# A change to a kernel

A Trainium2 kernel in raw Bass. Each change is traced through the code before it is run; then its result is given, and at the end why.

## The reference

~~~python
import numpy as np
import jax
import jax.numpy as jnp
def _softmax(x, axis=-1):
    return jax.nn.softmax(x, axis=axis)
def _gelu(x):
    return jax.nn.gelu(x, approximate=True)
def _silu(x):
    return jax.nn.silu(x)
def _sigmoid(x):
    return jax.nn.sigmoid(x)
def _layernorm(x, axis=-1, eps=1e-5):
    m = jnp.mean(x, axis=axis, keepdims=True)
    v = jnp.var(x, axis=axis, keepdims=True)
    return (x - m) / jnp.sqrt(v + eps)
def _scatter_add(tgt, idx, src, axis=0):
    return tgt.at[idx].add(src)
def _segment_sum(src, seg, n):
    return jax.ops.segment_sum(src, seg, n)
kernel_name = 'mk_adj_resnorm_d2_adj_128_f85322'
def setup_inputs(seed: int = 0):
    np.random.seed(seed)
    _w = jnp.asarray
    def _rec_inputs():
        import jax
        import jax.numpy as jnp
        _gk = jax.random.key(seed)
        x = -0.000929 + 1 * jax.random.normal(jax.random.fold_in(_gk, 1), (8192, 128), jnp.float32)
        _a = jax.random.bernoulli(jax.random.fold_in(_gk, 2), 0.00195312, (8192, 8192))
        _a = jnp.logical_or(_a, jnp.swapaxes(_a, -1, -2))
        _a = jnp.logical_or(_a, jnp.eye(8192, dtype=bool))
        _af = _a.astype(jnp.float32)
        adj = _af
        return x, adj
    x, adj = _rec_inputs()
    def _L0_gnn_setup():
        import jax, jax.numpy as jnp
        import numpy as np
        N, EMB, HID = (8192, 128, 128)
        key = jax.random.key(seed)
        k1, k2, k3, k4, k5, k6, k7, k8 = jax.random.split(key, 8)
        inlayer = jax.random.normal(k1, (N, EMB), dtype=jnp.float32)
        inlayer2 = jax.random.normal(k2, (N, 2 * EMB), dtype=jnp.float32)
        adj_mat = jax.random.randint(k3, (N, N), 0, 2).astype(jnp.float32)
        W1 = jax.random.normal(k4, (HID, 2 * EMB), dtype=jnp.float32) / np.sqrt(2 * EMB)
        w2 = jax.random.normal(k5, (HID,), dtype=jnp.float32) / np.sqrt(HID)
        b2 = jax.random.normal(k6, (), dtype=jnp.float32) * 0.01
        w3 = jax.random.normal(k7, (HID,), dtype=jnp.float32) / np.sqrt(HID)
        b3 = jax.random.normal(k8, (), dtype=jnp.float32) * 0.01
        return {'inlayer': inlayer, 'inlayer2': inlayer2, 'adj_mat': adj_mat, 'W1': W1, 'w2': w2, 'b2': b2, 'w3': w3, 'b3': b3}
    _L0_gnn_all = _L0_gnn_setup()
    _L0_gnn_in = {k: v for k, v in _L0_gnn_all.items() if k in ('inlayer2', 'W1', 'w2', 'b2', 'w3', 'b3', )}
    del _L0_gnn_all
    def _L1_gnn_setup():
        import jax, jax.numpy as jnp
        import numpy as np
        N = 8192
        D = 128
        EDGE_P = 0.005
        key = jax.random.key(seed)
        kx, ka, kb = jax.random.split(key, 3)
        x = jax.random.normal(kx, (N, D), dtype=jnp.float32)
        adj = (jax.random.uniform(ka, (N, N)) < EDGE_P).astype(jnp.float32)
        adj = jnp.maximum(adj, jnp.eye(N, dtype=jnp.float32))
        beta = jax.random.uniform(kb, (1,), dtype=jnp.float32)
        return {'x': x, 'adj': adj, 'beta': beta}
    _L1_gnn_all = _L1_gnn_setup()
    _L1_gnn_in = {k: v for k, v in _L1_gnn_all.items() if k in ('beta', )}
    del _L1_gnn_all
    return {
        "x": x,
        "adj": adj,
        "L0_gnn_inlayer2": _L0_gnn_in["inlayer2"],
        "L0_gnn_W1": _L0_gnn_in["W1"],
        "L0_gnn_w2": _L0_gnn_in["w2"],
        "L0_gnn_b2": _L0_gnn_in["b2"],
        "L0_gnn_w3": _L0_gnn_in["w3"],
        "L0_gnn_b3": _L0_gnn_in["b3"],
        "L1_gnn_beta": _L1_gnn_in["beta"],
    }
def reference(x, adj, L0_gnn_inlayer2, L0_gnn_W1, L0_gnn_w2, L0_gnn_b2, L0_gnn_w3, L0_gnn_b3, L1_gnn_beta):
    import jax
    import jax.numpy as jnp
    def _L0_gnn_ref(inlayer, inlayer2, adj_mat, W1, w2, b2, w3, b3):
        import jax, jax.numpy as jnp
        import numpy as np
        N, EMB, HID = (8192, 128, 128)
        in_fts = jnp.einsum('ne,he->nh', inlayer2, W1)
        f1 = in_fts @ w2 + b2
        f2 = in_fts @ w3 + b3
        logits = f1[:, None] + f2[None, :]
        logits = adj_mat * logits
        bias_mat = -1000000000.0 * (1.0 - (adj_mat > 0).astype(jnp.float32))
        coefs = jax.nn.softmax(jax.nn.leaky_relu(logits, 0.01) + bias_mat, axis=1)
        vals = coefs @ inlayer
        return vals
    def _L1_gnn_ref(x, adj, beta):
        import jax, jax.numpy as jnp
        import numpy as np
        N = 8192
        D = 128
        EDGE_P = 0.005
        norm2 = jnp.linalg.norm(x, axis=1, keepdims=True)
        cos = beta[0] * (x @ x.T) / (norm2 @ norm2.T + 1e-07)
        masked = cos + (1.0 - adj) * -1000000000.0
        P = jax.nn.softmax(masked, axis=1)
        return P @ x
    x = _layernorm(x + _L0_gnn_ref(x, L0_gnn_inlayer2, adj, L0_gnn_W1, L0_gnn_w2, L0_gnn_b2, L0_gnn_w3, L0_gnn_b3), axis=-1)
    x = _layernorm(x + _L1_gnn_ref(x, adj, L1_gnn_beta), axis=-1)
    return x
_drawn_inputs = setup_inputs
def setup_inputs(seed=0):
    import zlib
    import numpy as np
    out = dict(_drawn_inputs(seed))
    spreads = {}
    factors = {}
    for name, (base, spread) in spreads.items():
        noise = np.random.default_rng([zlib.crc32(name.encode()), seed]).standard_normal(out[name].shape)
        drawn = base * np.exp(spread * noise) if base else spread * noise
        out[name] = jnp.asarray(drawn.astype(out[name].dtype))
    for name, factor in factors.items():
        out[name] = (out[name] * factor).astype(out[name].dtype)
    return out
~~~

## The kernel

This version passes the check below. Parts that the changes do not touch are left out, as marked.

~~~python
from contextlib import ExitStack
import numpy as np
import concourse.bass as bass
from concourse import mybir
F32 = mybir.dt.float32
BF16 = mybir.dt.bfloat16
F16 = mybir.dt.float16
U16 = mybir.dt.uint16
U8 = mybir.dt.uint8
ALU = mybir.AluOpType
ACT = mybir.ActivationFunctionType
AX_X = mybir.AxisListType.X
ds = bass.ds
P = 128
N = 8192
D = 128
E2 = 256
JT = N // P
BLK = 512
NB = N // BLK
TB = BLK // P
GJ = 2
NG = JT // GJ
GW = GJ * BLK
CJ = 16
NC = JT // CJ
CG = CJ // GJ
BITS = 16
WPT = P // BITS
WB = BLK // BITS
SJ = 4
NS = JT // SJ
XA = D + 1
M0 = 4 * XA
M1 = 264
ONE = 7
HI = 8
LO = HI + D
M1N = M1 - ONE
PC = 8
SLOPE = 0.01
EPS = 1e-5
COS_EPS = 1e-7
BIG = 2.0 ** 100
TINY = 2.0 ** -100
XS = 32.0
MR = 4
AHEAD = 4
E0 = 12
E1 = 7
def wait(eng, sem, value):
    if isinstance(value, int) and value <= 0:
        return
    eng.wait_ge(sem, value)
def build_program(nc, x, adj, in2, w1, w2, b2, w3, b3, beta, ident_d, powers_d, out):
# ... lines 56 to 58 left out
    adj_rows = adj.rearrange("(b p t) c -> b p t c", p=P, t=TB)
    f1_dram = nc.dram_tensor("f1_scratch", (JT, P), F32, kind="Internal").ap()
    f1_blocks = f1_dram.rearrange("(b t) p -> b (t p)", t=TB)
    xs_dram = nc.dram_tensor("x1_scratch", (N, 4 * D), F16, kind="Internal").ap()
    xs_rows = xs_dram.rearrange("(t p) d -> p t d", p=P)
    with ExitStack() as whole:
        def keep(name, shape, dtype):
            return whole.enter_context(nc.sbuf_tensor(name, shape, dtype))
# ... lines 67 to 72 left out
        with ExitStack() as first:
            def sb(name, shape, dtype):
                return first.enter_context(nc.sbuf_tensor(name, shape, dtype))
            t = dict(
# ... lines 77 to 82 left out
                words=first.enter_context(nc.psum_tensor("words", [P, 2, 512], F32)),
                s_adj=[first.enter_context(nc.semaphore(name)) for name in ("s_adj_a", "s_adj_b")],
                s_read=first.enter_context(nc.semaphore("s_read")),
                s_bits=first.enter_context(nc.semaphore("s_bits")),
# ... lines 87 to 93 left out
def load_adj(nc, sp, t, adj_rows, b, c):
    s = c % 2
    wait(sp, t["s_read"], b * NS + (c - 1))
    sp.dma_start(t["stage"][:, s * TB * SJ * P:(s + 1) * TB * SJ * P].rearrange("p (t c) -> p t c", t=TB),
                 adj_rows[b, :, :, c * SJ * P:(c + 1) * SJ * P]).then_inc(t["s_adj"][s], 16)
# ... lines 99 to 111 left out
def take_words(nc, act, t, bits, b, c):
    act.wait_ge(t["s_read"], (b * NC + c + 1) * (NS // NC))
    nc.scalar.activation(
        bits[:, ds((b * NC + c) * CJ * WB, CJ * WB)].rearrange("p (j g t) -> p j g t", t=TB, g=WPT),
        t["words"][:, c % 2, :].rearrange("p (j t g) -> p j g t", t=TB, g=WPT), ACT.Copy).then_inc(t["s_bits"], 1)
def prepare(nc, adj_rows, bits, x_rows, in2_rows, w1, w2, b2, w3, b3, beta, ident_d, powers_d, f1_dram,
            ident16, ones16, mhalf, beta_scale, beta_shift, t):
    mov, f2big, alpha, gamma = t["mov"], t["f2big"], t["alpha"], t["gamma"]
    tiny_hi, tiny_lo = t["tiny_hi"], t["tiny_lo"]
    STEPS = JT // PC
    with ExitStack() as ctx:
        def sb(name, shape, dtype):
            return ctx.enter_context(nc.sbuf_tensor(name, shape, dtype))
        def sem(name):
            return ctx.enter_context(nc.semaphore(name))
# ... lines 127 to 153 left out
        ps_v = ctx.enter_context(nc.psum_tensor("ps_v", [P, 2 * E2], F32))
        ps_c = ctx.enter_context(nc.psum_tensor("ps_c", [P, 512], F32))
        ps_f = ctx.enter_context(nc.psum_tensor("ps_f", [P, 512], F32))
        ps_m = ctx.enter_context(nc.psum_tensor("ps_m", [P, 512], F32))
        ps_s = ctx.enter_context(nc.psum_tensor("ps_s", [P, 512], F32))
# ... lines 159 to 175 left out
        s_hi = sem("s_hi")
# ... lines 177 to 181 left out
        def _(sp):
            loads = [(ident[:, :], ident_d), (powers32[:, :], powers_d), (w1_sb[:, :], w1),
                     (w_col[:, 0:1], w2.rearrange("(h o) -> h o", o=1)),
                     (w_col[:, 1:2], w3.rearrange("(h o) -> h o", o=1)),
                     (row3[:, 0:1], b2), (row3[:, 1:2], b3),
                     (row3[:, 2:3], beta.rearrange("(a b) -> a b", a=1))]
            for dst, src in loads:
                sp.dma_start(dst, src).then_inc(s_const, 16)
            for c in range(NS):
                if 2 <= c < STEPS:
                    sp.wait_ge(s_f, c + 1)
                load_adj(nc, sp, t, adj_rows, 0, c)
            for c in range(2):
                load_adj(nc, sp, t, adj_rows, 1, c)
            sp.wait_ge(s_f1sb, 1)
            sp.dma_start(f1_dram, f1t[:, :]).then_inc(s_f1out, 16)
            sp.wait_ge(s_f1out, 16)
        @block.tensor
        def _(pe):
            pe.wait_ge(s_ones, 3)
            pe.wait_ge(s_rep, 2)
            pe.wait_ge(s_const, 16 * 8)
            for w in range(2):
                mm = nc.tensor.matmul(ps_v[:, w * E2:(w + 1) * E2], w_rep[:, w, :], w1_sb[:, :], start=True, stop=True)
            mm = nc.tensor.matmul(ps_c[:, 0:3], ones32[0:1, :], row3[:, :], start=True, stop=True)
            mm.then_inc(s_v, 1)
            nc.tensor.matmul(ps_f[:, 0:1], ones32[0:1, :], ones32[0:1, 0:1], start=True, stop=True).then_inc(s_cs, 2)
            for load in range(STEPS):
                pack_load(nc, pe, t, 0, load)
            pe.wait_ge(s_mx, 1)
            nc.tensor.transpose(ps_m[0:1, 0:P], mx[:, :], ident[:, :]).then_inc(s_mrow, 1)
            pe.wait_ge(s_mx, 2)
            nc.tensor.matmul(ps_m[:, P:P + 1], ones32[0:1, :], mx_one[:, :], start=True, stop=True,
                             skip_group_check=True).then_inc(s_mrow, 1)
            pe.wait_ge(s_chain, 3)
            nc.tensor.transpose(ps_f[0:JT, 0:P], f1[:, :], ident[:, :]).then_inc(s_f1t, 1)
            for k in range(STEPS):
                pack_load(nc, pe, t, 0, NS - STEPS + k)
                pe.wait_ge(s_xin[k % 2], (k // 2 + 1) * 16)
                pe.wait_ge(s_wx, k * 2 + 2)
                for j in range(PC):
                    mm = nc.tensor.matmul(ps_s[0:1, 0:XA], ones32[:, 0:1], x_ring[:, k % 2, j, :],
                                          start=False, stop=False, skip_group_check=True)
                mm.then_inc(s_cs, 1)
        @block.gpsimd
        def _(pool):
            nc.gpsimd.memset(mhalf[:, :], -0.5)
            for k in range(STEPS):
                pool.wait_ge(s_f, k + 1)
                pool.dma_start(in2_ring[:, k % 2, :, :], in2_rows[:, k * PC:(k + 1) * PC, :]).then_inc(s_in2[k % 2], 16)
            for k in range(STEPS):
                pool.wait_ge(s_cs, k + 1)
                pool.dma_start(x_ring[:, k % 2, :, 0:D], x_rows[:, k * PC:(k + 1) * PC, :]).then_inc(s_xin[k % 2], 16)
        @block.scalar
        def _(act):
            act.wait_ge(s_v, 1)
            nc.scalar.activation(v[:, :, :], ps_v[:, :].rearrange("p (w e) -> p w e", w=2), ACT.Copy)
            nc.scalar.activation(cols3[:, :], ps_c[:, 0:3], ACT.Copy).then_inc(s_vsb, 1)
            take_words(nc, act, t, bits, 0, 0)
            take_words(nc, act, t, bits, 0, 1)
            act.wait_ge(s_chain, 1)
            nc.scalar.activation(b_col[:, :], f2[:, :], ACT.Exp)
            nc.scalar.activation(d_col[:, :], f2[:, :], ACT.Exp, scale=SLOPE).then_inc(s_exp, 1)
            act.wait_ge(s_chain, 7)
            nc.scalar.activation(alpha[:, :], za[:, :], ACT.Exp)
            nc.scalar.activation(gamma[:, :], zg[:, :], ACT.Exp).then_inc(s_exp, 1)
            act.wait_ge(s_vsb, 1)
            nc.scalar.activation(beta_scale[:, :], cols3[:, 2:3], ACT.Copy, scale=1.0 / (XS * XS))
            for k in range(STEPS):
                if k == STEPS // 2:
                    take_words(nc, act, t, bits, 0, 2)
                for w in range(2):
                    act.wait_ge(s_wx, k * 2 + w + 1)
                    nc.scalar.activation(mov[:, ds(k * PC, PC), 2 * w * XA:(2 * w + 1) * XA],
                                         wx[:, k % 2, w, :, :], ACT.Copy).then_inc(s_hi, 1)
# ... lines 257 to 259 left out
            def chain(instruction):
                links[0] += 1
                instruction.then_inc(s_chain, 1)
                dve.wait_ge(s_chain, links[0])
# ... lines 264 to 311 left out
            def products(k):
                dve.wait_ge(s_xin[k % 2], (k // 2 + 1) * 16)
                wait(dve, s_lo, 2 * (k - 1))
                for w, factor in enumerate((b_col, d_col)):
                    nc.vector.tensor_tensor(
                        wx[:, k % 2, w, :, :], x_ring[:, k % 2, :, :],
                        factor[:, k * PC:(k + 1) * PC].unsqueeze(2).to_broadcast([P, PC, XA]), ALU.mult).then_inc(s_wx, 1)
            def low_parts(k):
                for w in range(2):
                    dve.wait_ge(s_hi, k * 2 + w + 1)
                    nc.vector.tensor_tensor(
                        mov[:, k * PC:(k + 1) * PC, (2 * w + 1) * XA:(2 * w + 2) * XA], wx[:, k % 2, w, :, :],
                        mov[:, k * PC:(k + 1) * PC, 2 * w * XA:(2 * w + 1) * XA], ALU.subtract).then_inc(s_lo, 1)
# ... lines 325 to 335 left out
def norm_rows(nc, dve, s_step, done, rows, stats, mv, ve):
    def statistics():
        dve.wait_ge(s_step, done)
        for i in range(TB):
            ins = nc.vector.bn_stats(stats[:, i, :], rows[:, i, :])
        ins.then_inc(s_step, 1)
    def moments():
        dve.wait_ge(s_step, done + 1)
        nc.vector.memset(ve[:, :], 0.0)
        for i in range(TB):
            ins = nc.vector.bn_aggr(mv[:, i, :], stats[:, i, :])
        ins.then_inc(s_step, 1)
    def variance():
        dve.wait_ge(s_step, done + 2)
        nc.vector.tensor_scalar(ve[:, :], mv[:, :, 1], EPS, None, ALU.add).then_inc(s_step, 1)
    return statistics, moments, variance
def chunk_words(bits, b, c):
    return bits[:, ds((b * NC + c) * CJ * WB, CJ * WB)].rearrange("p (j w) -> p j w", w=WB)
def layer0(nc, adj_rows, x_rows, f1_blocks, xs_rows, bits, ones16, mhalf, t):
    mov, f2big, alpha, gamma = t["mov"], t["f2big"], t["alpha"], t["gamma"]
    tiny_hi, tiny_lo = t["tiny_hi"], t["tiny_lo"]
    s_bits = t["s_bits"]
    with ExitStack() as ctx:
        def sb(name, shape, dtype):
            return ctx.enter_context(nc.sbuf_tensor(name, shape, dtype))
        def sem(name):
            return ctx.enter_context(nc.semaphore(name))
# ... lines 363 to 369 left out
        part = sb("part0", [P, TB, XA], F32)
        sums = sb("sums0", [P, TB, XA], F32)
        y = sb("y0", [P, TB, D], F32)
        x1 = sb("x1", [P, TB, D], F32)
        x1_out = sb("x1_out", [P, TB, 4 * D], F16)
        inv = sb("inv0", [P, TB], F32)
        stats = sb("stats0", [P, TB, 6], F32)
        mv = sb("mv0", [P, TB, 2], F32)
        ve = sb("ve0", [P, TB], F32)
        rstd = sb("rstd0", [P, TB], F32)
        n2 = sb("n2", [P, TB], F32)
        rnorm = sb("rnorm", [P, TB], F32)
        acc = ctx.enter_context(nc.psum_tensor("acc0", [P, TB, 512], F32))
        mask16 = mask[:, :].bitcast(BF16)
        s_f1row = sem("s_f1row")
        s_f1use = sem("s_f1use")
        s_side = sem("s_side")
        s_mask = sem("s_mask")
# ... lines 388 to 393 left out
        s_step = sem("s_step0")
        s_x = sem("s_x")
        s_pow = sem("s_pow0")
        s_rn = sem("s_rn")
        s_hi = sem("s_hi0")
        s_st = sem("s_st")
        block = ctx.enter_context(nc.Block())
        @block.sync
        def _(sp):
            def load_f1(b):
                wait(sp, s_f1use, b)
                sp.dma_start(f1_next[:, :], f1_blocks[ds(b, 1), :].broadcast_to([P, BLK])).then_inc(s_f1row, 16)
            def load_x(b):
                wait(sp, s_step, (b - 1) * E0 + 2)
                sp.dma_start(x_blk[:, :, :], x_rows[:, ds(b * TB, TB), :]).then_inc(s_x, 16)
            def store_x1(b):
                sp.wait_ge(s_step, (b + 1) * E0)
                sp.dma_start(xs_rows[:, ds(b * TB, TB), :], x1_out[:, :, :]).then_inc(s_st, 16)
            load_f1(0)
            for c in range(2, NS // 2):
                load_adj(nc, sp, t, adj_rows, 1, c)
            load_f1(1)
            load_x(0)
            for c in range(NS // 2, NS):
                load_adj(nc, sp, t, adj_rows, 1, c)
            with sp.Fori(1, NB - 1) as b:
                for c in range(NS):
                    load_adj(nc, sp, t, adj_rows, b + 1, c)
                    if c == NS // 2:
                        load_f1(b + 1)
                    if c == NS - 3:
                        store_x1(b - 1)
                        load_x(b)
            store_x1(NB - 2)
            load_x(NB - 1)
            store_x1(NB - 1)
            sp.wait_ge(s_st, 16 * (NB + 1))
        @block.tensor
        def _(pe):
            def block_sums(b, packs):
                for g in range(NG):
                    pe.wait_ge(s_lower, b * NG + g + 1)
                    for i in range(TB):
                        if g == 0:
                            pe.wait_ge(s_open, b * TB + i + 1)
                            for n, row in enumerate((tiny_hi, tiny_lo)):
                                nc.tensor.matmul(acc[:, i, 0:2 * XA], ones16[0:1, :], row[:, :],
                                                 start=(n == 0), stop=False, skip_group_check=True)
                        for j in range(GJ):
                            for w, weights in enumerate((upper, lower)):
                                for half in range(2):
                                    at = (2 * w + half) * XA
                                    mm = nc.tensor.matmul(
                                        acc[:, i, w * XA:(w + 1) * XA],
                                        weights[:, g % MR, j, i * P:(i + 1) * P],
                                        mov[:, g * GJ + j, at:at + XA],
                                        start=False, stop=False, skip_group_check=True)
                        if g == NG - 1 and i < TB - 1:
                            mm.then_inc(s_tile, 1)
                    mm.then_inc(s_used, 1)
                    if packs and g % 2 == 1:
                        pack_load(nc, pe, t, b + 1, g // 2)
            with pe.Fori(0, NB - 1) as b:
                block_sums(b, True)
            block_sums(NB - 1, False)
        @block.scalar
        def _(act):
            def finish_part(b):
                act.wait_ge(s_open, (b + 1) * TB)
                for i in range(TB):
                    if i < TB - 1:
                        act.wait_ge(s_tile, b * (TB - 1) + i + 1)
                    else:
                        act.wait_ge(s_used, (b + 1) * NG)
                    nc.scalar.activation(part[:, i, :], acc[:, i, XA:2 * XA], ACT.Copy,
                                         scale=gamma[:, ds(b * TB + i, 1)]).then_inc(s_part, 1)
            def finish_x1_high(b):
                act.wait_ge(s_step, b * E0 + 6)
                act.wait_ge(s_st, b * 16 + 16)
                nc.scalar.activation(x1_out[:, :, 0:D], x1[:, :, :], ACT.Copy).then_inc(s_hi, 1)
            def finish_xn_high(b):
                act.wait_ge(s_step, b * E0 + 10)
                nc.scalar.activation(x1_out[:, :, 2 * D:3 * D], y[:, :, :], ACT.Copy).then_inc(s_hi, 1)
            def block_sides(b, finish, packs):
                act.wait_ge(s_f1row, (b + 1) * 16)
                wait(act, s_side, b * NG)
                nc.scalar.activation(f1_row[:, :], f1_next[:, :], ACT.Copy).then_inc(s_f1use, 1)
                act.wait_ge(s_f1use, b + 1)
                for g in range(NG):
                    wait(act, s_upper, b * NG + g - 1)
                    for j in range(GJ):
                        jt = g * GJ + j
                        ins = nc.scalar.activation(side[:, g % 2, j * BLK:(j + 1) * BLK], f1_row[:, :], ACT.Relu,
                                                   bias=f2big[:, jt:jt + 1], scale=BIG)
                    ins.then_inc(s_side, 1)
                    if g == CG - 1:
                        take_words(nc, act, t, bits, b, NC - 1)
                    elif packs and g % CG == CG - 1:
                        take_words(nc, act, t, bits, b + 1, g // CG - 1)
                    if finish:
                        if g == 1:
                            finish_part(b - 1)
                        if g == 11:
                            finish_x1_high(b - 1)
                        if g == 15:
                            finish_xn_high(b - 1)
            block_sides(0, False, True)
            with act.Fori(1, NB - 1) as b:
                block_sides(b, True, True)
            block_sides(NB - 1, True, False)
            finish_part(NB - 1)
            finish_x1_high(NB - 1)
            finish_xn_high(NB - 1)
        @block.gpsimd
        def _(pool):
            with pool.Fori(0, NB) as b:
                pool.wait_ge(s_step, b * E0 + 5)
                nc.gpsimd.tensor_tensor(rstd[:, :], ve[:, :], mhalf[:, :], ALU.pow).then_inc(s_pow, 1)
                pool.wait_ge(s_step, b * E0 + 9)
                nc.gpsimd.tensor_tensor(rnorm[:, :], n2[:, :], mhalf[:, :], ALU.pow).then_inc(s_rn, 1)
        @block.vector
        def _(dve):
            def spread(b, c):
                wait(dve, s_lower, b * NG + c * CG)
                dve.wait_ge(s_bits, b * NC + c + 1)
                source = chunk_words(bits, b, c)
                target = mask[:, :].rearrange("p (j k w) -> p j k w", k=BITS, w=WB)
                for k in range(BITS):
                    shift, op = (14 - k, ALU.logical_shift_left) if k < 15 else (1, ALU.logical_shift_right)
                    ins = nc.vector.tensor_scalar(target[:, :, k, :], source, shift, 0x4000, op, ALU.bitwise_and)
                ins.then_inc(s_mask, 1)
            def make_upper(b, g):
                m = (g % CG) * GW
                dve.wait_ge(s_side, b * NG + g + 1)
                if g % CG == 0:
                    dve.wait_ge(s_mask, b * NC + g // CG + 1)
                wait(dve, s_used, b * NG + g + 1 - MR)
                nc.vector.tensor_tensor(upper[:, g % MR, :, :].rearrange("p j i -> p (j i)"), side[:, g % 2, :],
                                        mask16[:, m:m + GW], ALU.min).then_inc(s_upper, 1)
            def make_lower(b, g):
                m = (g % CG) * GW
                dve.wait_ge(s_upper, b * NG + g + 1)
                nc.vector.tensor_tensor(lower[:, g % MR, :, :].rearrange("p j i -> p (j i)"), mask16[:, m:m + GW],
                                        upper[:, g % MR, :, :].rearrange("p j i -> p (j i)"),
                                        ALU.subtract).then_inc(s_lower, 1)
            def finish(b):
                base = b * E0
                def gather_sums():
                    for i in range(TB):
                        dve.wait_ge(s_part, b * TB + i + 1)
                        nc.vector.scalar_tensor_tensor(
                            out=sums[:, i, :], in0=acc[:, i, 0:XA], scalar=alpha[:, ds(b * TB + i, 1)],
                            in1=part[:, i, :], op0=ALU.mult, op1=ALU.add).then_inc(s_open, 1)
                def invert():
                    dve.wait_ge(s_open, (b + 2) * TB)
                    nc.vector.reciprocal(inv[:, :], sums[:, :, D]).then_inc(s_step, 1)
                def residual():
                    dve.wait_ge(s_step, base + 1)
                    dve.wait_ge(s_x, (b + 1) * 16)
                    for i in range(TB):
                        ins = nc.vector.scalar_tensor_tensor(
                            out=y[:, i, :], in0=sums[:, i, 0:D], scalar=inv[:, i:i + 1], in1=x_blk[:, i, :],
                            op0=ALU.mult, op1=ALU.add)
                    ins.then_inc(s_step, 1)
                statistics, moments, variance = norm_rows(nc, dve, s_step, base + 2, y, stats, mv, ve)
                def scale_rows():
                    dve.wait_ge(s_pow, b + 1)
                    for i in range(TB):
                        ins = nc.vector.tensor_scalar(x1[:, i, :], y[:, i, :], mv[:, i, 0:1], rstd[:, i:i + 1],
                                                      ALU.subtract, ALU.mult)
                    ins.then_inc(s_step, 1)
                def norm_a():
                    nc.vector.tensor_tensor(n2[:, :], rstd[:, :], rstd[:, :], ALU.mult).then_inc(s_step, 1)
                def norm_b():
                    dve.wait_ge(s_step, base + 7)
                    nc.vector.tensor_tensor(n2[:, :], n2[:, :], mv[:, :, 1], ALU.mult).then_inc(s_step, 1)
                def norm_c():
                    dve.wait_ge(s_step, base + 8)
                    nc.vector.tensor_scalar(n2[:, :], n2[:, :], float(D), COS_EPS, ALU.mult, ALU.add)\
                        .then_inc(s_step, 1)
                def normed_rows():
                    dve.wait_ge(s_rn, b + 1)
                    for i in range(TB):
                        ins = nc.vector.tensor_scalar(y[:, i, :], x1[:, i, :], rnorm[:, i:i + 1], XS,
                                                      ALU.mult, ALU.mult)
                    ins.then_inc(s_step, 1)
                def x1_low():
                    dve.wait_ge(s_hi, b * 2 + 1)
                    nc.vector.tensor_tensor(x1_out[:, :, D:2 * D], x1[:, :, :], x1_out[:, :, 0:D],
                                            ALU.subtract).then_inc(s_step, 1)
                def xn_low():
                    dve.wait_ge(s_hi, b * 2 + 2)
                    nc.vector.tensor_tensor(x1_out[:, :, 3 * D:4 * D], y[:, :, :], x1_out[:, :, 2 * D:3 * D],
                                            ALU.subtract).then_inc(s_step, 1)
                return {1: gather_sums, 2: invert, 3: residual, 4: statistics, 5: moments, 6: variance,
                        8: scale_rows, 9: norm_a, 10: norm_b, 11: norm_c, 13: normed_rows, 14: x1_low, 18: xn_low}
            def block_masks(b, steps):
                for g in range(NG):
                    if g % CG == 0:
                        spread(b, g // CG)
                    make_upper(b, g)
                    if g % CG:
                        make_lower(b, g - 1)
                    if g % CG == CG - 1:
                        make_lower(b, g)
                    if g in steps:
                        steps[g]()
            nc.vector.memset(inv[:, :], 0.0).then_inc(s_open, TB)
            nc.vector.memset(n2[:, :], 0.0).then_inc(s_st, 16)
            block_masks(0, {})
            with dve.Fori(1, NB) as b:
# ... lines 605 to 607 left out
def layer1(nc, xs_rows, out_rows, bits, ident16, ones16, mhalf, beta_scale, beta_shift):
    TT = 4
    TL = 2 * TT
    LS = 4
    with ExitStack() as ctx:
        def sb(name, shape, dtype):
            return ctx.enter_context(nc.sbuf_tensor(name, shape, dtype))
        def sem(name):
            return ctx.enter_context(nc.semaphore(name))
        mov = sb("mov1", [P, JT, M1], F16)
        xnt = sb("xnt", [P, 2, N], F16)
        mask = sb("mask1", [P, CJ * BLK // 2], U16)
        exps = sb("exps", [P, 2, GW], F32)
        wts = sb("wts", [P, MR * GW], F32)
# ... lines 622 to 626 left out
        sums = sb("sums1", [P, TB, XA], F32)
        inv = sb("inv1", [P, TB], F32)
        y = sb("y1", [P, TB, D], F32)
        result = sb("result", [P, TB, D], F32)
        stats = sb("stats1", [P, TB, 6], F32)
        mv = sb("mv1", [P, TB, 2], F32)
        ve = sb("ve1", [P, TB], F32)
        rstd = sb("rstd1", [P, TB], F32)
        acc = ctx.enter_context(nc.psum_tensor("acc1", [P, TB, 512], F32))
        scores = ctx.enter_context(nc.psum_tensor("scores", [P, 2, GJ, BLK], F32))
        mask8 = mask[:, :].bitcast(U8)
        wts_hi = wts[:, :].bitcast(BF16)
        xn_in = wts[:, :].bitcast(F16).rearrange("p (t d) -> p t d", d=2 * D)
        s_mov = sem("s_mov")
        s_one = sem("s_one")
        s_xn = [sem(f"s_xn_{k}") for k in range(LS)]
# ... lines 643 to 655 left out
        s_open = sem("s_open1")
        s_step = sem("s_step1")
        s_pow = sem("s_pow1")
        s_st = sem("s_st1")
        block = ctx.enter_context(nc.Block())
        @block.sync
        def _(sp):
            for k in range(JT // TL):
                wait(sp, s_turn, 2 * (k - LS + 1))
                at = k % LS * TL
                sp.dma_start(xn_in[:, at:at + TL, :], xs_rows[:, k * TL:(k + 1) * TL, 2 * D:4 * D])\
                    .then_inc(s_xn[k % LS], 16)
            for k in range(JT // PC):
                sp.dma_start(mov[:, k * PC:(k + 1) * PC, HI:M1],
                             xs_rows[:, k * PC:(k + 1) * PC, 0:2 * D]).then_inc(s_mov, 16)
            def store(b):
                sp.wait_ge(s_step, (b + 1) * E1)
                sp.dma_start(out_rows[:, ds(b * TB, TB), :], result[:, :, :]).then_inc(s_st, 16)
            with sp.Fori(0, NB) as b:
                store(b)
            sp.wait_ge(s_st, 16 * (NB + 1))
        @block.tensor
        def _(pe):
            for k in range(JT // TT):
                load = k // 2
                if k % 2 == 0:
                    pe.wait_ge(s_xn[load % LS], (load // LS + 1) * 16)
                wait(pe, s_thi, k - 1)
                wait(pe, s_tlo, k - 1)
                for half in range(2):
                    for i in range(TT):
# ... lines 687 to 692 left out
            def make_scores(b, g, slot, n):
                wait(pe, s_exps, n - 1)
                for j in range(GJ):
                    for m, (left, right) in enumerate(((0, 0), (0, 1), (1, 0))):
                        mm = nc.tensor.matmul(scores[:, slot, j, :],
                                              xnt[:, left, ds((g * GJ + j) * P, P)],
                                              xnt[:, right, ds(b * BLK, BLK)],
                                              start=(m == 0), stop=(m == 2))
                mm.then_inc(s_scores, 1)
# ... lines 702 to 719 left out
                def chunk(c, start, end):
                    for q in range(CG):
                        g = c * CG + q
                        weigh(b, g, q, start and q == 0, end and q == CG - 1)
                        if not end or q < CG - AHEAD:
                            make_scores(b, g + AHEAD, (q + AHEAD) % 2, b * NG + g + AHEAD)
                        elif not last:
                            make_scores(b + 1, q - (CG - AHEAD), (q + AHEAD) % 2, b * NG + g + AHEAD)
# ... lines 728 to 744 left out
        def _(act):
            for k in range(JT // TT):
                act.wait_ge(s_turn, k + 1)
                nc.scalar.activation(xnt[:, 0, k * TT * P:(k + 1) * TT * P], scores[:, k % 2, 0, :],
                                     ACT.Copy).then_inc(s_thi, 1)
            def make_exps(b, g):
                act.wait_ge(s_scores, b * NG + g + 1)
                wait(act, s_wts, b * NG + g - 1)
                nc.scalar.activation(exps[:, g % 2, :], scores[:, g % 2, :, :].rearrange("p j i -> p (j i)"), ACT.Exp,
                                     bias=beta_shift[:, 0:1], scale=beta_scale[:, 0:1]).then_inc(s_exps, 1)
            def finish_part(b):
                act.wait_ge(s_open, (b + 1) * TB)
                for i in range(TB):
                    if i < TB - 1:
                        act.wait_ge(s_tile, b * (TB - 1) + i + 1)
                    else:
                        act.wait_ge(s_used, (b + 1) * NG)
                    nc.scalar.activation(part[:, i, 1:XA], acc[:, i, XA:M1N], ACT.Copy).then_inc(s_part, 1)
            def block_exps(b, finish):
                for g in range(NG):
                    make_exps(b, g)
                    if finish and g == 1:
                        finish_part(b - 1)
            block_exps(0, False)
            with act.Fori(1, NB) as b:
                block_exps(b, True)
            finish_part(NB - 1)
        @block.gpsimd
        def _(pool):
            with pool.Fori(0, NB) as b:
                pool.wait_ge(s_step, b * E1 + 6)
                nc.gpsimd.tensor_tensor(rstd[:, :], ve[:, :], mhalf[:, :], ALU.pow).then_inc(s_pow, 1)
        @block.vector
        def _(dve):
            nc.vector.memset(mov[:, :, ONE:HI], 1.0).then_inc(s_one, 1)
            nc.vector.memset(part[:, :, 0:1], 0.0).then_inc(s_open, TB)
            nc.vector.memset(inv[:, :], 0.0).then_inc(s_st, 16)
            for k in range(JT // TT):
                dve.wait_ge(s_turn, k + 1)
                nc.vector.tensor_copy(xnt[:, 1, k * TT * P:(k + 1) * TT * P], scores[:, k % 2, 1, :]).then_inc(s_tlo, 1)
            dve.wait_ge(s_cs, 1)
            nc.vector.tensor_scalar(tiny32[:, :], acc[0:1, 0, 0:M1N], TINY, None, ALU.mult).then_inc(s_cs, 1)
            dve.wait_ge(s_cs, 2)
            nc.vector.tensor_copy(tiny_hi[:, :], tiny32[:, :]).then_inc(s_cs, 1)
            dve.wait_ge(s_cs, 3)
            nc.vector.tensor_tensor(tiny_lo[:, :], tiny32[:, :], tiny_hi[:, :], ALU.subtract).then_inc(s_tiny, 1)
            def spread(b, c):
                wait(dve, s_wts, b * NG + c * CG)
                source = chunk_words(bits, b, c)
                target = mask[:, :].rearrange("p (j k w) -> p j k w", k=BITS // 2, w=WB)
                for k in range(BITS // 2):
                    ins = nc.vector.tensor_scalar(target[:, :, k, :], source, k, 0x0101,
                                                  ALU.logical_shift_right, ALU.bitwise_and)
                ins.then_inc(s_mask, 1)
            def make_weights(b, g):
                m = (g % CG) * GW
                at = (g % MR) * GW
                dve.wait_ge(s_exps, b * NG + g + 1)
                if g % CG == 0:
                    dve.wait_ge(s_mask, b * NC + g // CG + 1)
                wait(dve, s_used, b * NG + g + 1 - MR)
                rows = "p (j h r) -> p j h r"
                nc.vector.tensor_tensor(wts[:, at:at + GW].rearrange(rows, j=GJ, h=2),
                                        exps[:, g % 2, :].rearrange(rows, j=GJ, h=2),
                                        mask8[:, m:m + GW].rearrange("p (j r h) -> p j h r", j=GJ, h=2),
                                        ALU.mult).then_inc(s_wts, 1)
            def make_low(b, g):
                at = (g % MR) * GW
                dve.wait_ge(s_wts, b * NG + g + 1)
                nc.vector.tensor_tensor(low[:, g % MR, :, :].rearrange("p j i -> p (j i)"), wts[:, at:at + GW],
                                        wts_hi[:, 2 * at + 1:2 * (at + GW):2], ALU.subtract).then_inc(s_low, 1)
            def finish(b):
                base = b * E1
                def gather_sums():
                    for i in range(TB):
                        dve.wait_ge(s_part, b * TB + i + 1)
                        nc.vector.tensor_tensor(sums[:, i, :], acc[:, i, 0:XA], part[:, i, :], ALU.add)\
                            .then_inc(s_open, 1)
                def invert():
                    dve.wait_ge(s_open, (b + 2) * TB)
                    nc.vector.reciprocal(inv[:, :], sums[:, :, 0]).then_inc(s_step, 1)
                def residual_high():
                    dve.wait_ge(s_step, base + 1)
                    for i in range(TB):
                        ins = nc.vector.scalar_tensor_tensor(
                            out=y[:, i, :], in0=sums[:, i, 1:XA], scalar=inv[:, i:i + 1],
                            in1=mov[:, b * TB + i, HI:LO], op0=ALU.mult, op1=ALU.add)
                    ins.then_inc(s_step, 1)
                def residual_low():
                    dve.wait_ge(s_step, base + 2)
                    nc.vector.tensor_tensor(y[:, :, :], y[:, :, :], mov[:, ds(b * TB, TB), LO:M1],
                                            ALU.add).then_inc(s_step, 1)
                statistics, moments, variance = norm_rows(nc, dve, s_step, base + 3, y, stats, mv, ve)
                def scale_rows():
                    dve.wait_ge(s_pow, b + 1)
                    dve.wait_ge(s_st, b * 16 + 16)
                    for i in range(TB):
                        ins = nc.vector.tensor_scalar(result[:, i, :], y[:, i, :], mv[:, i, 0:1], rstd[:, i:i + 1],
                                                      ALU.subtract, ALU.mult)
                    ins.then_inc(s_step, 1)
                return {1: gather_sums, 2: invert, 3: residual_high, 4: residual_low, 5: statistics, 6: moments,
                        7: variance, 9: scale_rows}
            def block_weights(b, steps):
                for g in range(NG):
                    if g % CG == 0:
                        spread(b, g // CG)
                    make_weights(b, g)
                    if g % CG:
                        make_low(b, g - 1)
                    if g % CG == CG - 1:
                        make_low(b, g)
                    if g in steps:
                        steps[g]()
# ... lines 858 to 862 left out
def kernel(**inputs):
# ... lines 864 to 875 left out
    def dram(name):
        a = arrays[name]
        return nc.dram_tensor(name, a.shape, mybir.dt.from_np(a.dtype), kind="ExternalInput").ap()
    aps = [dram("in_" + name) for name in names]
    out = nc.dram_tensor("out", (N, D), F32, kind="ExternalOutput").ap()
# ... lines 881 to 884 left out
~~~

## The check

Each version is built for the chip and then run in the instruction-level simulator with its race detector on. The run must end, and the outputs must be finite and agree with the reference within bounds. A version can fail by a data race, a semaphore race, a deadlock, NaN or inf, wrong values, a read of memory that it has not written, or a refusal by the build. The simulator fills memory that was never written with NaN and refuses most reads of bytes that still belong to an earlier tile.

## Change 1, to the kernel above

~~~diff
--- before.py
+++ after.py
@@ -47,7 +47,8 @@
 MR = 4
 AHEAD = 4
 E0 = 12
-E1 = 7
+E1 = 6
+XR = 3 * D
 def wait(eng, sem, value):
     if isinstance(value, int) and value <= 0:
         return
@@ -59,7 +60,7 @@
     adj_rows = adj.rearrange("(b p t) c -> b p t c", p=P, t=TB)
     f1_dram = nc.dram_tensor("f1_scratch", (JT, P), F32, kind="Internal").ap()
     f1_blocks = f1_dram.rearrange("(b t) p -> b (t p)", t=TB)
-    xs_dram = nc.dram_tensor("x1_scratch", (N, 4 * D), F16, kind="Internal").ap()
+    xs_dram = nc.dram_tensor("x1_scratch", (N, XR), F32, kind="Internal").ap()
     xs_rows = xs_dram.rearrange("(t p) d -> p t d", p=P)
     with ExitStack() as whole:
         def keep(name, shape, dtype):
@@ -370,8 +371,7 @@
         part = sb("part0", [P, TB, XA], F32)
         sums = sb("sums0", [P, TB, XA], F32)
         y = sb("y0", [P, TB, D], F32)
-        x1 = sb("x1", [P, TB, D], F32)
-        x1_out = sb("x1_out", [P, TB, 4 * D], F16)
+        x1_flat = sb("x1_flat", [P, TB * XR], F32)
         inv = sb("inv0", [P, TB], F32)
         stats = sb("stats0", [P, TB, 6], F32)
         mv = sb("mv0", [P, TB, 2], F32)
@@ -381,6 +381,9 @@
         rnorm = sb("rnorm", [P, TB], F32)
         acc = ctx.enter_context(nc.psum_tensor("acc0", [P, TB, 512], F32))
         mask16 = mask[:, :].bitcast(BF16)
+        x1_rows = x1_flat[:, :].rearrange("p (t d) -> p t d", t=TB)
+        x1 = x1_rows[:, :, 0:D]
+        x1_out = x1_flat[:, :].bitcast(F16).rearrange("p (t d) -> p t d", t=TB)
         s_f1row = sem("s_f1row")
         s_f1use = sem("s_f1use")
         s_side = sem("s_side")
@@ -408,7 +411,7 @@
                 sp.dma_start(x_blk[:, :, :], x_rows[:, ds(b * TB, TB), :]).then_inc(s_x, 16)
             def store_x1(b):
                 sp.wait_ge(s_step, (b + 1) * E0)
-                sp.dma_start(xs_rows[:, ds(b * TB, TB), :], x1_out[:, :, :]).then_inc(s_st, 16)
+                sp.dma_start(xs_rows[:, ds(b * TB, TB), :], x1_rows).then_inc(s_st, 16)
             load_f1(0)
             for c in range(2, NS // 2):
                 load_adj(nc, sp, t, adj_rows, 1, c)
@@ -421,9 +424,9 @@
                     load_adj(nc, sp, t, adj_rows, b + 1, c)
                     if c == NS // 2:
                         load_f1(b + 1)
-                    if c == NS - 3:
+                        load_x(b)
+                    if c == NS - 1:
                         store_x1(b - 1)
-                        load_x(b)
             store_x1(NB - 2)
             load_x(NB - 1)
             store_x1(NB - 1)
@@ -469,11 +472,10 @@
                                          scale=gamma[:, ds(b * TB + i, 1)]).then_inc(s_part, 1)
             def finish_x1_high(b):
                 act.wait_ge(s_step, b * E0 + 6)
-                act.wait_ge(s_st, b * 16 + 16)
-                nc.scalar.activation(x1_out[:, :, 0:D], x1[:, :, :], ACT.Copy).then_inc(s_hi, 1)
+                nc.scalar.activation(x1_out[:, :, 2 * D:3 * D], x1, ACT.Copy).then_inc(s_hi, 1)
             def finish_xn_high(b):
                 act.wait_ge(s_step, b * E0 + 10)
-                nc.scalar.activation(x1_out[:, :, 2 * D:3 * D], y[:, :, :], ACT.Copy).then_inc(s_hi, 1)
+                nc.scalar.activation(x1_out[:, :, 4 * D:5 * D], y[:, :, :], ACT.Copy).then_inc(s_hi, 1)
             def block_sides(b, finish, packs):
                 act.wait_ge(s_f1row, (b + 1) * 16)
                 wait(act, s_side, b * NG)
@@ -493,9 +495,9 @@
                     if finish:
                         if g == 1:
                             finish_part(b - 1)
-                        if g == 11:
+                        if g == 18:
                             finish_x1_high(b - 1)
-                        if g == 15:
+                        if g == 26:
                             finish_xn_high(b - 1)
             block_sides(0, False, True)
             with act.Fori(1, NB - 1) as b:
@@ -558,6 +560,7 @@
                 statistics, moments, variance = norm_rows(nc, dve, s_step, base + 2, y, stats, mv, ve)
                 def scale_rows():
                     dve.wait_ge(s_pow, b + 1)
+                    dve.wait_ge(s_st, b * 16 + 16)
                     for i in range(TB):
                         ins = nc.vector.tensor_scalar(x1[:, i, :], y[:, i, :], mv[:, i, 0:1], rstd[:, i:i + 1],
                                                       ALU.subtract, ALU.mult)
@@ -579,14 +582,14 @@
                     ins.then_inc(s_step, 1)
                 def x1_low():
                     dve.wait_ge(s_hi, b * 2 + 1)
-                    nc.vector.tensor_tensor(x1_out[:, :, D:2 * D], x1[:, :, :], x1_out[:, :, 0:D],
+                    nc.vector.tensor_tensor(x1_out[:, :, 3 * D:4 * D], x1, x1_out[:, :, 2 * D:3 * D],
                                             ALU.subtract).then_inc(s_step, 1)
                 def xn_low():
                     dve.wait_ge(s_hi, b * 2 + 2)
-                    nc.vector.tensor_tensor(x1_out[:, :, 3 * D:4 * D], y[:, :, :], x1_out[:, :, 2 * D:3 * D],
+                    nc.vector.tensor_tensor(x1_out[:, :, 5 * D:6 * D], y[:, :, :], x1_out[:, :, 4 * D:5 * D],
                                             ALU.subtract).then_inc(s_step, 1)
-                return {1: gather_sums, 2: invert, 3: residual, 4: statistics, 5: moments, 6: variance,
-                        8: scale_rows, 9: norm_a, 10: norm_b, 11: norm_c, 13: normed_rows, 14: x1_low, 18: xn_low}
+                return {1: gather_sums, 2: invert, 5: residual, 10: statistics, 11: moments, 12: variance,
+                        14: scale_rows, 18: norm_a, 19: norm_b, 20: norm_c, 22: normed_rows, 23: x1_low, 27: xn_low}
             def block_masks(b, steps):
                 for g in range(NG):
                     if g % CG == 0:
@@ -614,7 +617,7 @@
             return ctx.enter_context(nc.sbuf_tensor(name, shape, dtype))
         def sem(name):
             return ctx.enter_context(nc.semaphore(name))
-        mov = sb("mov1", [P, JT, M1], F16)
+        mov_flat = sb("mov1", [P, JT * M1], F16)
         xnt = sb("xnt", [P, 2, N], F16)
         mask = sb("mask1", [P, CJ * BLK // 2], U16)
         exps = sb("exps", [P, 2, GW], F32)
@@ -627,15 +630,20 @@
         sums = sb("sums1", [P, TB, XA], F32)
         inv = sb("inv1", [P, TB], F32)
         y = sb("y1", [P, TB, D], F32)
+        x1_blk = sb("x1_blk", [P, TB * D], F32)
         result = sb("result", [P, TB, D], F32)
         stats = sb("stats1", [P, TB, 6], F32)
         mv = sb("mv1", [P, TB, 2], F32)
         ve = sb("ve1", [P, TB], F32)
         rstd = sb("rstd1", [P, TB], F32)
+        shift = sb("shift", [P, TB], F32)
         acc = ctx.enter_context(nc.psum_tensor("acc1", [P, TB, 512], F32))
         scores = ctx.enter_context(nc.psum_tensor("scores", [P, 2, GJ, BLK], F32))
         mask8 = mask[:, :].bitcast(U8)
         wts_hi = wts[:, :].bitcast(BF16)
+        mov = mov_flat[:, :].rearrange("p (j m) -> p j m", m=M1)
+        mov_rows = mov_flat[:, :].bitcast(F32).rearrange("p (j m) -> p j m", m=M1 // 2)
+        xn_rows = wts[:, :].rearrange("p (t d) -> p t d", d=D)
         xn_in = wts[:, :].bitcast(F16).rearrange("p (t d) -> p t d", d=2 * D)
         s_mov = sem("s_mov")
         s_one = sem("s_one")
@@ -656,6 +664,8 @@
         s_open = sem("s_open1")
         s_step = sem("s_step1")
         s_pow = sem("s_pow1")
+        s_x = sem("s_x1")
+        s_norm = sem("s_norm")
         s_st = sem("s_st1")
         block = ctx.enter_context(nc.Block())
         @block.sync
@@ -663,16 +673,22 @@
             for k in range(JT // TL):
                 wait(sp, s_turn, 2 * (k - LS + 1))
                 at = k % LS * TL
-                sp.dma_start(xn_in[:, at:at + TL, :], xs_rows[:, k * TL:(k + 1) * TL, 2 * D:4 * D])\
+                sp.dma_start(xn_rows[:, at:at + TL, :], xs_rows[:, k * TL:(k + 1) * TL, 2 * D:3 * D])\
                     .then_inc(s_xn[k % LS], 16)
             for k in range(JT // PC):
-                sp.dma_start(mov[:, k * PC:(k + 1) * PC, HI:M1],
-                             xs_rows[:, k * PC:(k + 1) * PC, 0:2 * D]).then_inc(s_mov, 16)
+                sp.dma_start(mov_rows[:, k * PC:(k + 1) * PC, HI // 2:M1 // 2],
+                             xs_rows[:, k * PC:(k + 1) * PC, D:2 * D]).then_inc(s_mov, 16)
+            def load_x1(b):
+                wait(sp, s_step, (b - 1) * E1 + 2)
+                sp.dma_start(x1_blk[:, :].rearrange("p (t d) -> p t d", t=TB), xs_rows[:, ds(b * TB, TB), 0:D]).then_inc(s_x, 16)
             def store(b):
-                sp.wait_ge(s_step, (b + 1) * E1)
+                sp.wait_ge(s_norm, (b + 2) * TB)
                 sp.dma_start(out_rows[:, ds(b * TB, TB), :], result[:, :, :]).then_inc(s_st, 16)
-            with sp.Fori(0, NB) as b:
-                store(b)
+            load_x1(0)
+            with sp.Fori(1, NB) as b:
+                load_x1(b)
+                store(b - 1)
+            store(NB - 1)
             sp.wait_ge(s_st, 16 * (NB + 1))
         @block.tensor
         def _(pe):
@@ -760,25 +776,35 @@
                     else:
                         act.wait_ge(s_used, (b + 1) * NG)
                     nc.scalar.activation(part[:, i, 1:XA], acc[:, i, XA:M1N], ACT.Copy).then_inc(s_part, 1)
+            def finish_norm(b):
+                act.wait_ge(s_step, (b + 1) * E1)
+                act.wait_ge(s_st, b * 16 + 16)
+                for i in range(TB):
+                    nc.scalar.activation(result[:, i, :], y[:, i, :], ACT.Identity, bias=shift[:, i:i + 1],
+                                         scale=rstd[:, i:i + 1]).then_inc(s_norm, 1)
             def block_exps(b, finish):
                 for g in range(NG):
                     make_exps(b, g)
                     if finish and g == 1:
                         finish_part(b - 1)
+                    if finish and g == 18:
+                        finish_norm(b - 1)
             block_exps(0, False)
             with act.Fori(1, NB) as b:
                 block_exps(b, True)
             finish_part(NB - 1)
+            finish_norm(NB - 1)
         @block.gpsimd
         def _(pool):
             with pool.Fori(0, NB) as b:
-                pool.wait_ge(s_step, b * E1 + 6)
+                pool.wait_ge(s_step, b * E1 + 5)
                 nc.gpsimd.tensor_tensor(rstd[:, :], ve[:, :], mhalf[:, :], ALU.pow).then_inc(s_pow, 1)
         @block.vector
         def _(dve):
             nc.vector.memset(mov[:, :, ONE:HI], 1.0).then_inc(s_one, 1)
             nc.vector.memset(part[:, :, 0:1], 0.0).then_inc(s_open, TB)
             nc.vector.memset(inv[:, :], 0.0).then_inc(s_st, 16)
+            nc.vector.memset(ve[:, :], 0.0).then_inc(s_norm, TB)
             for k in range(JT // TT):
                 dve.wait_ge(s_turn, k + 1)
                 nc.vector.tensor_copy(xnt[:, 1, k * TT * P:(k + 1) * TT * P], scores[:, k % 2, 1, :]).then_inc(s_tlo, 1)
@@ -823,27 +849,23 @@
                 def invert():
                     dve.wait_ge(s_open, (b + 2) * TB)
                     nc.vector.reciprocal(inv[:, :], sums[:, :, 0]).then_inc(s_step, 1)
-                def residual_high():
+                def residual():
                     dve.wait_ge(s_step, base + 1)
+                    dve.wait_ge(s_norm, b * TB + TB)
+                    dve.wait_ge(s_x, (b + 1) * 16)
                     for i in range(TB):
                         ins = nc.vector.scalar_tensor_tensor(
                             out=y[:, i, :], in0=sums[:, i, 1:XA], scalar=inv[:, i:i + 1],
-                            in1=mov[:, b * TB + i, HI:LO], op0=ALU.mult, op1=ALU.add)
+                            in1=x1_blk[:, i * D:(i + 1) * D], op0=ALU.mult, op1=ALU.add)
                     ins.then_inc(s_step, 1)
-                def residual_low():
-                    dve.wait_ge(s_step, base + 2)
-                    nc.vector.tensor_tensor(y[:, :, :], y[:, :, :], mov[:, ds(b * TB, TB), LO:M1],
-                                            ALU.add).then_inc(s_step, 1)
-                statistics, moments, variance = norm_rows(nc, dve, s_step, base + 3, y, stats, mv, ve)
-                def scale_rows():
+                statistics, moments, variance = norm_rows(nc, dve, s_step, base + 2, y, stats, mv, ve)
+                def less_mean():
                     dve.wait_ge(s_pow, b + 1)
-                    dve.wait_ge(s_st, b * 16 + 16)
-                    for i in range(TB):
-                        ins = nc.vector.tensor_scalar(result[:, i, :], y[:, i, :], mv[:, i, 0:1], rstd[:, i:i + 1],
-                                                      ALU.subtract, ALU.mult)
-                    ins.then_inc(s_step, 1)
-                return {1: gather_sums, 2: invert, 3: residual_high, 4: residual_low, 5: statistics, 6: moments,
-                        7: variance, 9: scale_rows}
+                    nc.vector.scalar_tensor_tensor(
+                        out=shift[:, :], in0=mv[:, :, 0], scalar=-1.0, in1=rstd[:, :],
+                        op0=ALU.mult, op1=ALU.mult).then_inc(s_step, 1)
+                return {1: gather_sums, 2: invert, 4: residual, 6: statistics, 10: moments, 11: variance,
+                        13: less_mean}
             def block_weights(b, steps):
                 for g in range(NG):
                     if g % CG == 0:
~~~

### Trace

1. Diff, in order.
- E1 goes 7→6; XR=384. `xs_dram` becomes F32 rows of 384.
- Layer 0: `x1` and `x1_out` become views of `x1_flat`. `store_x1` moves to c==15 and `load_x` to c==8. ACT finishes move to g 18 and 26. `scale_rows` gains the `s_st` wait. DVE steps are re-spaced.
- Layer 1: `mov_flat` with F16 and F32 views, `xn_rows`, `x1_blk`, `shift`, `s_x`, `s_norm`. There is a new `load_x1`; `store` waits on `s_norm`; ACT gains `finish_norm`; pool waits on +5; a DVE `ve` memset is added; `residual` and `less_mean` replace three steps.

2. Do the bytes of the new row agree? `x1_flat` holds 4·384 F32 = 6144 B, which equals the old 2048+4096. Per row, F32 0:128 is x1. F16 256:384 and 384:512 (high, low) are F32 128:256. F16 512:640 and 640:768 (xn) are F32 256:384. `x1_low` writes 3D:4D and `xn_low` writes 5D:6D; with the two ACT copies and x1 itself from `scale_rows` the whole 768 halves are written before `store_x1`, so the store reads nothing unwritten.
Layer 1 reads D:2D into `mov_rows` 4:132, which is F16 8:264 (HI:M1); column 7 is the memset of ones. `xn_rows` is 32 rows of 128 F32, the same bytes as `xn_in` with 32 rows of 256 F16. F32 to F32 copies carry no cast, so the sync queue may issue them. Finite F16 pairs never have an all-ones F32 exponent, since 0x7BFF is the largest, so no NaN pattern appears. The map is consistent.

3. Are the views legal? `mov_flat` bitcast F16→F32 widens: 16896 halves give 8448 words, M1//2=132, 64·132=8448. Contiguous and even. The printed lines show only narrowing bitcasts elsewhere; nothing printed refuses this one. `mov[:, :, ONE:HI]` and the PE's reads index a 3-D AP, as `mask16` and `xn_in` are indexed. Lines in weigh that read `mov` are partly left out.

4. Does x1 get overwritten while a store reads it? The old ACT line `act.wait_ge(s_st, b * 16 + 16)` is gone; the same wait is now in `scale_rows`, the first writer of `x1_flat` for block b. ACT's copy waits for step b·12+6, which is that instruction, so the order carries over. Block 0: 16 from the n2 memset. Block 1: 32, needing store 0. Block 15: 256, store 14. Closed. The ACT read of x1 against the next `scale_rows` closes through `x1_low`, which waited for `s_hi`.

5. Layer 0 step count: invert 1, residual 2, statistics 3, moments 4, variance 5, scale 6, norm_a to norm_c 7–9, normed 10, lows 11 and 12. Still E0=12, and the pool's +5 and +9 hold.

6. Can the moved SP lines deadlock? Trip B=1: at c=8 `load_x(1)` waits s_step ≥ 2, residual(0), in DVE block 1 at g=5. By then SP has issued loads 0–8 of block 2. `make_upper(1,5)` needs s_used 34, two groups of PE block 1, and PE first needs load 9 at g=19. No cycle.
At c=15 `load_adj(2,15)` waits for s_read 46, pack 13, PE g=27, which needs lower(27), made in DVE g=28, after `xn_low` at g=27. So `store_x1(0)`, waiting for 12, is met at once or soon, and load 15 is already issued for PE's g=31. (The inside of pack_load is left out.)
`scale_rows(1)` in block 2 at g=14 needs store 0, issued at the end of trip 1. Last: trip 14 issues store 13; after the loop store 14 waits 180, finish(14), in DVE block 15, whose scale needs store 13. Then `load_x(15)` feeds the tail's residual. No cycle.

7. ACT against DVE in layer 0: ACT at g=18 waits for step 6, issued at DVE g=14. DVE g=14 needs side 14 only, already done. DVE g=23 needs s_hi from ACT g=18, which asks only s_upper up to group 16. ACT g=26 wants step 10 from DVE g=22; DVE g=27 needs side 27, issued after ACT's g=26 finish. Orders agree.

8. Layer 1 step count: invert 1, residual 2, statistics 3 (`done`=base+2), moments 4, variance 5, `less_mean` 6. E1=6, pool waits b·6+5. Correct.

9. Is `x1_blk` raced? `load_x1(0)` has wait value −4, skipped. `load_x1(1)` waits 2: residual(0) complete. Residual(b) waits s_x ≥ (b+1)·16, so only one load is in flight per count. Source rows were completed by layer 0's final wait for 16·17. No race.

10. `y`, `shift`, `rstd`, `result` against ACT: `s_norm` starts with TB=4 from the memset; finish_norm(b) adds four. Residual(b) waits 4b+4: b=0 the memset, b=1 eight, finish_norm(0) done; b=15 sixty-four. So `y` is free, and `shift` and `rstd`, written later behind that residual, are free too. `finish_norm(b)` waits s_step (b+1)·6, which follows `less_mean`, which waited for `s_pow`; y, shift and rstd are therefore visible. It also waits s_st 16b+16 before writing `result`; b=1 needs store 0. `store(b)` waits 4(b+2), reached only after finish_norm(b).

11. Can different increments meet one wait? `s_norm`: finish_norm(0) needs s_step 6, behind residual(0), which waited for the memset's four. `s_st`: finish_norm(0) waits for the memset's 16 before any store can start. Both orders are fixed. SP's end waits 16·17 = 16 + 16 stores.

12. Layer 1 liveness: SP runs load 0, then load b, store b−1, then store 15. Load b needs residual(b−1), DVE block b at g=4; store b−1 needs ACT g=18 of block b, which needs `less_mean` at DVE g=13. `make_weights(13)` needs exps 13 and `s_used` through group 9; ACT at g=18 needs weights 16. Residual(b) in block b+1 needs load b, issued before store b−1. No cycle. The tail finish_norm(15) follows finish_part(15).

13. New `ve` memset against the `moments` memset: same engine, and residual(0) waits s_norm, so ordered. `inv` memset to reciprocal: DVE waits `s_cs` and others between, and the reciprocal waits (b+2)·TB on s_open after `gather_sums`, which follows; the wait on s_st was never ahead of it.

14. Operands: Identity with per-partition bias and scale in SBUF is a form the Trainium skill describes, computing func(scale·in+bias): y·rstd − mean·rstd, matching the old result. Identity and Copy-like functions sit in every table set by that account. `less_mean` has SBUF F32 [P,4] inputs, −1·mean·rstd. Space grows by 2 KiB plus a small tile in layer 1, whose larger tiles total roughly 183 KB against about 208 KiB.

15. Weighing. No fault found. The riskiest new access is ACT's read of `y` and `shift` beside the next residual, closed by `dve.wait_ge(s_norm, b * TB + TB)`. The other residual risk is the widening bitcast of `mov_flat`. A pass is the forecast.

Verdict before the run: it passes the check (chance of passing: 86 in 100).

### Result

The version passed the check.

## Why change 1 passed

A near version produced NaN or inf:

~~~text
NonfiniteError: x1_flat has 2041 nan elements, 0.5190531412760417%
~~~

From that version to this one (the hunks that bear on the fault; 4 others are left out):

~~~diff
--- before.py
+++ after.py
@@ -61,5 +61,5 @@
     f1_dram = nc.dram_tensor("f1_scratch", (JT, P), F32, kind="Internal").ap()
     f1_blocks = f1_dram.rearrange("(b t) p -> b (t p)", t=TB)
-    xs_dram = nc.dram_tensor("x1_scratch", (N, XS0), F16, kind="Internal").ap()
+    xs_dram = nc.dram_tensor("x1_scratch", (N, XR), F32, kind="Internal").ap()
     xs_rows = xs_dram.rearrange("(t p) d -> p t d", p=P)
     with ExitStack() as whole:
@@ -372,5 +372,5 @@
         sums = sb("sums0", [P, TB, XA], F32)
         y = sb("y0", [P, TB, D], F32)
-        x1_flat = sb("x1_flat", [P, TB * XS0], F16)
+        x1_flat = sb("x1_flat", [P, TB * XR], F32)
         inv = sb("inv0", [P, TB], F32)
         stats = sb("stats0", [P, TB, 6], F32)
@@ -382,6 +382,7 @@
         acc = ctx.enter_context(nc.psum_tensor("acc0", [P, TB, 512], F32))
         mask16 = mask[:, :].bitcast(BF16)
-        x1_out = x1_flat[:, :].rearrange("p (t d) -> p t d", t=TB)
-        x1 = x1_flat[:, :].bitcast(F32).rearrange("p (t d) -> p t d", t=TB)[:, :, 0:D]
+        x1_rows = x1_flat[:, :].rearrange("p (t d) -> p t d", t=TB)
+        x1 = x1_rows[:, :, 0:D]
+        x1_out = x1_flat[:, :].bitcast(F16).rearrange("p (t d) -> p t d", t=TB)
         s_f1row = sem("s_f1row")
         s_f1use = sem("s_f1use")
@@ -411,5 +412,5 @@
             def store_x1(b):
                 sp.wait_ge(s_step, (b + 1) * E0)
-                sp.dma_start(xs_rows[:, ds(b * TB, TB), :], x1_out).then_inc(s_st, 16)
+                sp.dma_start(xs_rows[:, ds(b * TB, TB), :], x1_rows).then_inc(s_st, 16)
             load_f1(0)
             for c in range(2, NS // 2):
~~~

`x1_flat` holds both kinds of value per row: 128 F32 numbers of x1, then four groups of 128 F16 parts in the same bytes. The easiest break is the type under which the store reads them.

In the near version `x1_flat` was `[P, TB * XS0]` F16 and `store_x1` sent `x1_out`, so the F32 bytes of x1 were read as halves. The message's share gives 2041/0.005190531 = 393216 elements, exactly 128·4·768: the whole tensor counted as F16. x1 supplies 128·4·128 = 65536 low halves with nearly random bits; about 1 in 32 has exponent 31, hence about 2048, close to 2041. The message does not name the instruction; likely it is the store.

The passing lines are `x1_flat = sb("x1_flat", [P, TB * XR], F32)` and `sp.dma_start(xs_rows[:, ds(b * TB, TB), :], x1_rows)`. Read as F32, x1 is itself. A pair of finite F16 values cannot form an F32 exponent of 255, because the upper half would need exponent 31 while a finite half stops at 0x7BFF. The loads into `mov_rows`, `xn_rows` and `x1_blk` follow the same type.

The bytes that the store moves are alike in both versions: the count fixes 768 halves per row, which is 384 F32. The rule comes from the message and the float formats.

On a chip. No chip run of this version is shown, and a pass in the simulator leaves that open.

The trace in hindsight. Step 2 decided the real risk: "Finite F16 pairs never have an all-ones F32 exponent, since 0x7BFF is the largest, so no NaN pattern appears." That is exactly what the near version lacked, in the other direction. Its byte map recounts correctly: 6144 B, columns 8:264, 32 rows of 128. Step 3 slips in two asides that change nothing: `mask16` is a 2-D AP, read as `mask16[:, m:m + GW]`, and its bitcast does not narrow, since `spread` fills 16·16·32 = 8192 elements and `mask16` is read up to column 8192.

The result settles step 3's doubt about the widening bitcast of `mov_flat`, and the build's acceptance of the space that step 14 estimated, where the lines for `low` and part of the tiles are left out. The wait counts of steps 4, 6 and 10 hold on recount: 256 for block 15, 46, 180, 64; so do the group numbers of step 12. Steps 3 and 6 touch left-out lines of weigh and pack_load and say so.

To carry over. When a change packs F32 and F16 values into one buffer, check under which type each whole-buffer copy reads the bytes: F32 bits read as F16 can show NaN to the checker, while finite F16 pairs read as F32 cannot.
